# A change to a kernel

A Trainium2 kernel in raw Bass. Each change is traced through the code before it is run; then its result is given, and at the end why.

## The inputs

From the reference program:

~~~python
kernel_name = 'mk_seq_postln_d1_jaxref_r8_7c0e26'
_drawn_inputs = setup_inputs
def setup_inputs(seed: int=0):
    np.random.seed(seed)
    _w = jnp.asarray
    def _L0_attn_setup():
        import jax, jax.numpy as jnp
        import numpy as np
        B, T, D = (1, 256, 512)
        H, G = (32, 8)
        HD = D // H
        REP = H // G
        KV_DIM = 2 * HD * G
        key = jax.random.key(seed)
        k0, k1, k2, k3 = jax.random.split(key, 4)
        x = jax.random.normal(k0, (B, T, D), dtype=jnp.float32)
        Wq = jax.random.normal(k1, (D, D), dtype=jnp.float32) * 0.02
        Wkv = jax.random.normal(k2, (D, KV_DIM), dtype=jnp.float32) * 0.02
        Wo = jax.random.normal(k3, (D, D), dtype=jnp.float32) * 0.02
        bo = jnp.zeros((D,), dtype=jnp.float32)
        return {'x': x, 'Wq': Wq, 'Wkv': Wkv, 'Wo': Wo, 'bo': bo}
    _L0_attn_in = _L0_attn_setup()
    def _L0_ffn_setup():
        import jax, jax.numpy as jnp
        import numpy as np
        B_, S, D_IN, D_OUT = (4, 256, 512, 512)
        N, RANK, ALPHA = (8, 16, 32)
        SCALE = ALPHA / RANK
        key = jax.random.key(seed)
        kx, ka, kb, kw, kbias = jax.random.split(key, 5)
        x = jax.random.normal(kx, (B_, S, D_IN), dtype=jnp.float32)
        lora_A = jax.random.normal(ka, (N, RANK, D_IN), dtype=jnp.float32) * (1.0 / np.sqrt(D_IN))
        lora_B = jax.random.normal(kb, (N, D_OUT, RANK), dtype=jnp.float32) * (1.0 / np.sqrt(RANK))
        W = jax.random.normal(kw, (D_OUT, D_IN), dtype=jnp.float32) * (1.0 / np.sqrt(D_IN))
        bias = jax.random.normal(kbias, (D_OUT,), dtype=jnp.float32) * 0.01
        lora_weights = jnp.full((N,), 1.0 / N, dtype=jnp.float32)
        return {'x': x, 'lora_A': lora_A, 'lora_B': lora_B, 'W': W, 'bias': bias, 'lora_weights': lora_weights}
    _L0_ffn_in = _L0_ffn_setup()
    _d = {'L0_attn_x': _L0_attn_in['x'], 'L0_attn_Wq': _L0_attn_in['Wq'], 'L0_attn_Wkv': _L0_attn_in['Wkv'], 'L0_attn_Wo': _L0_attn_in['Wo'], 'L0_attn_bo': _L0_attn_in['bo'], 'L0_ffn_lora_A': _L0_ffn_in['lora_A'], 'L0_ffn_lora_B': _L0_ffn_in['lora_B'], 'L0_ffn_W': _L0_ffn_in['W'], 'L0_ffn_bias': _L0_ffn_in['bias'], 'L0_ffn_lora_weights': _L0_ffn_in['lora_weights']}
    _x0 = _d['L0_attn_x']
    _d['L0_attn_x'] = jax.random.normal(jax.random.fold_in(jax.random.key(seed), 1), (1, 1024, 512), dtype=_x0.dtype)
    del _x0
    return _d
def setup_inputs(seed=0):
    import zlib
    import numpy as np
    out = dict(_drawn_inputs(seed))
    spreads = {'L0_attn_bo': (0.0, 0.1), 'L0_ffn_lora_weights': (0.125, 0.2)}
    factors = {'L0_attn_Wq': 8.0, 'L0_attn_Wkv': 3.362, 'L0_attn_Wo': 3.759, 'L0_ffn_bias': 8.0}
    for name, (base, spread) in spreads.items():
        noise = np.random.default_rng([zlib.crc32(name.encode()), seed]).standard_normal(out[name].shape)
        drawn = base * np.exp(spread * noise) if base else spread * noise
        out[name] = jnp.asarray(drawn.astype(out[name].dtype))
    for name, factor in factors.items():
        out[name] = (out[name] * factor).astype(out[name].dtype)
    return out
~~~

## The kernel

This version passes the check below. Parts that the changes do not touch are left out, as marked.

~~~python
import numpy as np
import concourse.bass as bass
from concourse import mybir
from contextlib import ExitStack
F32 = mybir.dt.float32
F32R = mybir.dt.float32r
BF16 = mybir.dt.bfloat16
ACT = mybir.ActivationFunctionType
ALU = mybir.AluOpType
AX = mybir.AxisListType.X
P = 128
LOWEST = -3.0e38
# ... lines 13 to 15 left out
def postln_kernel(nc, x, wq, wkv, wo, bo, lora_a, lora_b, w, bias, lora_w, xt, out):
    _, T, D = x.shape
    N_LORA, RANK, _ = lora_a.shape
    HD = 16
    H = D // HD
    G = wkv.shape[2] // HD
    REP = H // G
    NC = D // P
    NT = T // P
    HT = T // 2
    TB = HT // P
    KD = G * HD
    HC = P // HD
# ... lines 29 to 31 left out
    NPART = 3
    ROWS = 6 * HD
    NROW = ROWS + NPART
    NU = 2 * G
    CYCLES = [(u, s, p) for u in range(NU) for s in range(2) for p in range(2 * (u // G) + s + 1)]
    FIRST = [CYCLES.index((u, 0, 0)) for u in range(NU)]
    NCYC = len(CYCLES)
    LEAD = 3
    SLOTS = 5
    NP_BUF = 3
    def half_of(u):
        return u // G
    HQ = HT // 2
# ... lines 45 to 61 left out
    CHUNKS = []
    for u in range(NU):
        for qb in range(TB):
# ... lines 65 to 67 left out
    UNIT_CHUNKS = [sum(1 for ch in CHUNKS if ch[0] < u) for u in range(NU + 1)]
    def chunk_cost(ch):
        _, qb, own, heads = ch
# ... lines 71 to 74 left out
    for ch in CHUNKS:
        COST.append(COST[-1] + chunk_cost(ch))
    def rows_cycle(u):
        return (FIRST[u] - (LEAD if u > 1 else 2)) if u else -1
    ROWS_AT = {rows_cycle(u): u for u in range(1, NU)}
# ... lines 80 to 91 stand in the diff
    BLOCK_CYCLES = 2 * (2 + 1 + 4)
    BY_ACT = ("V", "VT")
    PROJ = [j for j in JOBS if j[0] in ("K", "Q")]
    PROJ_A = sum(1 for j in JOBS[:NJOB_A] if j in PROJ)
    def chunks_of_job(n, part):
        before, due = PLAN_A[n - 1][1] if n else 0, PLAN_A[n][1]
        a, b = (before + (max(before, due) - before) * p // 3 for p in (part, part + 1))
        return range(a, b)
    def nth(job, kinds):
        return sum(1 for j in JOBS[:JOB[job] + 1] if j[0] in kinds)
# ... lines 102 to 108 stand in the diff
        FILL[FIRST[G] + BLOCK_CYCLES * b + at] = job
    assert len(FILL) == len(LATER + STEPS) and max(FILL) < NCYC - 2 and not set(FILL) & set(ROWS_AT)
# ... lines 111 to 130 stand in the diff
    def dve_time(c):
        return DVE_FILL[FILL[c - 1][0]] if c - 1 in FILL else 0
    def level(chunks, cycles):
        total = COST[chunks[-1] + 1] - COST[chunks[0]]
# ... lines 135 to 158 left out
    PV_BANK, MISC = 6, 7
    def place_banks():
# ... lines 161 to 181 left out
        for cyc in range(NCYC):
            if cyc > until:
                held = None
            for j, lot in enumerate(chunks_of_cycle(cyc)):
                for n in lot:
                    take_chunk(n, [bank for bank in oldest if bank != held][0])
                if cyc in FILL and j == (0 if FILL[cyc][0] in LONG else 1):
                    held, until = take_misc(FILL[cyc], cyc)
# ... lines 190 to 196 stand in the diff
            ("T2", 3), ("WO", 2), ("T3", 0), ("WO", 3), ("T3", 1), ("FF", 0), ("T3", 2), ("FF", 1), ("T3", 3),
            ("FF", 2), ("FF", 3)]
    TAIL_ACT = [("T2", 0), ("T2", 1), ("T2", 2), ("N1", 0), ("T2", 3), ("N1", 1), ("T3", 0), ("N1", 2), ("T3", 1),
                ("N1", 3), ("T3", 2), ("N2", 0), ("T3", 3), ("N2", 1), ("N2", 2)]
# ... lines 201 to 207 left out
    def tail_bank(kind, i, k=0):
# ... lines 209 to 212 left out
    with ctx:
        def sb(name, shape, dt=F32):
            return ctx.enter_context(nc.sbuf_tensor(name, shape, dt))
        def sem(name):
            return ctx.enter_context(nc.semaphore(name))
# ... lines 218 to 222 left out
        XT = sb("XT", [P, 2, NC, T], F32R)
        WE = XT[:, 0, :, 0:D]
        WEL = XT[:, 1, :, 0:D]
        CT = XT[:, :, :, D:D + 2 * P].rearrange("p a c (b t) -> p b a c t", b=2)
        X1T = XT[:, :, :, D + 2 * P:D + 4 * P].rearrange("p a c (b t) -> p b a c t", b=2)
        WQ = sb("WQ", [P, 2, NC, D + 2 * KD], F32R)
        QS = sb("QS", [P, SLOTS, REP, HT], BF16)
        KS = sb("KS", [P, G, T], BF16)
        VX = sb("VX", [P, NT, G, 2 * HD])
        PB = sb("PB", [P, NP_BUF, REP, HT])
        parts = sb("parts", [P, 2, NPART, HT], BF16)
        bias_bc = sb("bias_bc", [P, D])
        ident = sb("ident", [P, P])
        ident_bf = sb("ident_bf", [P, P], BF16)
        mask = sb("mask", [P, HT], BF16)
# ... lines 238 to 243 stand in the diff
        NM2 = sb("NM2", [P, 2, TB, REP])
        NMP = sb("NMP", [P, 2, TB, NPART, REP], BF16)
        NMR = sb("NMR", [P, 2, HT], BF16)
        stats = sb("stats", [P, 4, 6])
# ... lines 248 to 262 left out
        def Y(n):
            return TC[:, 8, :] if n < 2 * TB else RAW[:, n % 4, :]
        norm_order = [(kind, b) for c, (kind, b, _) in FILL.items() if kind in ("WO", "FF")]
        norm_order += [(kind, B0 + i) for kind, i in TAIL if kind in ("WO", "FF")]
        NORM = {job: n for n, job in enumerate(norm_order)}
        PS = ctx.enter_context(nc.psum_tensor("PS", [P, 8, 512], F32))
        scr_q = nc.dram_tensor("scr_q", (2, NC, NPART, P, HT), BF16).ap()
# ... lines 270 to 276 stand in the diff
        wk_in, wq_in, ab_in, w_in, wo_in, bo_in = (sem(n) for n in (
            "wk_in", "wq_in", "ab_in", "w_in", "wo_in", "bo_in"))
        wq_rest_in, wv_in = sem("wq_rest_in"), sem("wv_in")
        consts = sem("consts")
# ... lines 281 to 287 left out
        wq_high, wq_split = sem("wq_high"), sem("wq_split")
        b_scaled = sem("b_scaled")
        wo_high, wo_split = sem("wo_high"), sem("wo_split")
# ... lines 291 to 297 stand in the diff
        max_read = sem("max_read")
        nm_ready = sem("nm_ready")
        nm_parts = sem("nm_parts")
        nm_turned = sem("nm_turned")
        nm_rows = sem("nm_rows")
        nm_in = sem("nm_in")
# ... lines 304 to 321 left out
        def freed(job):
            kind, b, _ = job
            if kind == "rows":
                return nm_rows, b + 1
            if kind in ("T1a", "T1b"):
                return ctx_ready, 2 * b + (2 if kind == "T1b" else 1)
            if kind in ("T2", "WO", "T3", "FF"):
                return {"T2": ct_ready, "WO": y1_read, "T3": x1t_ready, "FF": y2_read}[kind], b + 1
            if kind in BY_ACT:
                return v_read, nth(job, BY_ACT)
            return job_freed, nth(job, DVE_KINDS)
# ... lines 333 to 342 stand in the diff
            return wq_raw[:, :, k * P:(k + 1) * P]
        x_v = x.rearrange("a (h b p) d -> (a h) p b d", h=2, p=P)
        out_v = out.rearrange("a (b p) d -> (a b) p d", p=P)
        block = ctx.enter_context(nc.Block())
        @block.sync
        def _(sp):
            def load_turned(h):
                half = slice(h * HT, (h + 1) * HT)
                for c in range(NC):
                    sp.dma_start(XR[:, c, half], xt[c * P:(c + 1) * P, half]).then_inc(x_in[h][c], 16)
# ... lines 353 to 358 left out
            def parts_to_dram(n):
                kind, h, c = PROJ[n]
                sp.wait_ge(parts_ready, n + 1)
# ... lines 362 to 366 left out
            def load_keys(h, groups, landed):
                parts_landed(PROJ.index(("K", h, 0)))
                src = scr_k[h].rearrange("a (d g) t -> a d g t", g=G)[:, :, groups, :]
                for k, a in enumerate((0, 0, 0, 1, 1, 2)):
                    sp.dma_start(KS[k * HD:(k + 1) * HD, groups, h * HT:(h + 1) * HT], src[a]).then_inc(landed, 16)
            def load_queries(u):
                h, g = divmod(u, G)
                slot = u % SLOTS
                c, j0 = divmod(g * REP, HC)
                if u >= SLOTS:
                    sp.wait_ge(scores, SCORE_BANKS[FIRST[u - SLOTS + 1]])
                parts_landed(PROJ.index(("Q", h, c)))
                row = 0
                for run in (3, 2, 1):
                    sp.dma_start(QS[row:row + run * HD, slot, :, :],
                                 scr_q[h, c, 0:run].rearrange("a (d j) t -> (a d) j t", j=HC)[:, j0:j0 + REP, :])\
                        .then_inc(qs_in[slot], 16)
                    row += run * HD
            def move_maxima(u):
                sp.wait_ge(nm_rows, u + 1)
                for a in range(NPART):
                    sp.dma_start(QS[ROWS + a:ROWS + a + 1, u % SLOTS, :, :], NMR[a * REP:(a + 1) * REP, u % 2, :])\
                        .then_inc(nm_in, 16)
# ... lines 390 to 410 stand in the diff
                if cyc in WO_AT:
                    c = slice(2 * WO_AT.index(cyc), 2 * WO_AT.index(cyc) + 2)
                    sp.dma_start(wo_raw[:, c, :], wo.rearrange("(c p) n -> p c n", p=P)[:, c, :]).then_inc(wo_in, 16)
                if cyc == LORA_AT:
# ... lines 415 to 419 left out
                if cyc in X_AT:
                    for c in range(2 * NC):
                        sp.wait_ge(*x_split(c // NC, c % NC))
                    for b in range(2 * X_AT.index(cyc), 2 * X_AT.index(cyc) + 2):
                        sp.dma_start(X[:, b, :], x_v[b // TB][:, b % TB, :]).then_inc(x_back, 16)
                if cyc in W_AT:
                    sp.wait_ge(wq_split, NC)
# ... lines 427 to 441 left out
        def _(pool):
            step = [0]
            def link(ins):
                step[0] += 1
                ins.then_inc(pool_step, 1)
                pool.wait_ge(pool_step, step[0])
            def constant(ins, n):
                ins.then_inc(consts, 1)
                pool.wait_ge(consts, n)
            def low_part(n):
                pool.wait_ge(rest_split, n + 1)
                s = n % 2
                nc.gpsimd.tensor_tensor(parts[:, s, 2, :], rest[:, s, :], parts[:, s, 1, :], ALU.subtract)\
                    .then_inc(parts_ready, 1)
# ... lines 456 to 467 left out
                                        ALU.subtract).then_inc(wq_split, 1)
            def x_low_half(h, c):
                half = slice(h * HT, (h + 1) * HT)
# ... lines 471 to 476 stand in the diff
            nc.gpsimd.tensor_tensor(WQ[:, 1, :, D + KD:D + 2 * KD], wv_raw,
                                    WQ[:, 0, :, D + KD:D + 2 * KD].bitcast(F32), ALU.subtract).then_inc(wv_split, 1)
# ... lines 479 to 487 stand in the diff
                nc.gpsimd.tensor_tensor(WEL[:, c, :], w_raw[:, c, :], WE[:, c, :].bitcast(F32), ALU.subtract)\
                    .then_inc(we_split, 1)
            def residual_input(b):
# ... lines 491 to 496 left out
                nc.gpsimd.tensor_tensor(WQ[:, 1, c, 0:D], wo_raw[:, c, :], WQ[:, 0, c, 0:D].bitcast(F32),
                                        ALU.subtract).then_inc(wo_split, 1)
            def split_maxima(u):
# ... lines 500 to 506 stand in the diff
                link(nc.gpsimd.tensor_copy(NMP[:, par, :, 1, :], NM2[:, par, :, :]))
                nc.gpsimd.tensor_tensor(NMP[:, par, :, 2, :], NM2[:, par, :, :], NMP[:, par, :, 1, :],
                                        ALU.subtract).then_inc(nm_parts, 1)
# ... lines 510 to 549 left out
        def _(act):
            def act_job(n):
                kind, h, c = JOBS[n]
                if kind == "WE":
                    act.wait_ge(*freed(JOBS[n]))
                    nc.scalar.activation(WE[:, c, :], w_raw[:, c, :], ACT.Copy).then_inc(we_high, 1)
                    return
                act.wait_ge(job_done, n + 1)
                if kind == "V":
                    nc.scalar.activation(vT, job_bank(n), ACT.Copy).then_inc(v_read, 1)
                elif kind == "VT":
                    nc.scalar.activation(VX[:, h * TB:(h + 1) * TB, :, 0:HD],
                                         job_bank(n).rearrange("p (b g d) -> p b g d", b=TB, d=HD), ACT.Copy)\
                        .then_inc(v_read, 1)
                else:
# ... lines 565 to 581 stand in the diff
                    act.wait_ge(we_split, NC)
                if u >= G + 4:
                    act.wait_ge(wo_split, NC)
                cols = slice(s * HQ, (s + 1) * HQ)
                nc.scalar.activation(RAW[:, u, cols], PS[:, PV_BANK, cols], ACT.Copy).then_inc(raw_out, 1)
            def context_high(b, bank):
# ... lines 588 to 590 left out
                nc.scalar.activation(CT[:, b % 2, 0, :, :], blocks(PS[:, bank, :]), ACT.Copy).then_inc(ct_hi, 1)
            def x1_high(b, bank):
# ... lines 593 to 595 left out
                nc.scalar.activation(X1T[:, b % 2, 0, :, :], blocks(PS[:, bank, :]), ACT.Copy).then_inc(x1_hi, 1)
            def scaled(result, n, ready):
                s = slice(n % 4, n % 4 + 1)
                act.wait_ge(ln_root, n + 1)
                nc.scalar.activation(result, Y(n), ACT.Identity, bias=shift[:, s], scale=rstd[:, s])                    .then_inc(ready, 1)
# ... lines 601 to 609 left out
            def wq_high_half(k):
                act.wait_ge(wq_rest_in if k else wq_in, 16)
                nc.scalar.activation(wq_part(0, k), wq_part_raw(k), ACT.Copy).then_inc(wq_high, 1)
            def wo_high_half(c):
                act.wait_ge(wo_in, 32)
                act.wait_ge(job_done, JOB[("Q", 1, NC - 1)] + 1)
                nc.scalar.activation(WQ[:, 0, c, 0:D], wo_raw[:, c, :], ACT.Copy).then_inc(wo_high, 1)
            def x_high_half(h, c):
                half = slice(h * HT, (h + 1) * HT)
                act.wait_ge(x_in[h][c], 16)
                nc.scalar.activation(XT[:, 0, c, half], XR[:, c, half], ACT.Copy).then_inc(x_high, 1)
            act.wait_ge(wk_in, 16)
            nc.scalar.activation(WQ[:, 0, :, D:D + KD], wk_raw, ACT.Copy).then_inc(wk_high, 1)
            for c in range(NC):
                x_high_half(0, c)
# ... lines 625 to 643 stand in the diff
                if cyc - 2 in LAST_OF:
                    evacuate(*LAST_OF[cyc - 2])
                for k in range(len(pieces(cyc))):
                    e = SCORE_BANKS[cyc] + k
                    act.wait_ge(scores, e + 1)
                    nc.scalar.activation(PB[:, cyc % NP_BUF, k, :], PS[:, score_bank(e), :], ACT.Exp, scale=SCALE)\
                        .then_inc(probs, 1)
                    kind, b, _ = FILL.get(cyc - 2, ("", 0, 0))
                    if k == 0 and kind == "WO":
                        first_norm(b)
# ... lines 654 to 660 stand in the diff
                if FILL.get(cyc - 1) in PROJ:
                    middle_part(PROJ.index(FILL[cyc - 1]))
                if kind == "T2":
                    context_high(b, MISC_BANK[job])
                if kind == "T3":
# ... lines 666 to 681 left out
        def _(dve):
            step = [0]
            def link(ins):
                step[0] += 1
                ins.then_inc(dve_step, 1)
                dve.wait_ge(dve_step, step[0])
            def chunk_max(n):
                u, qb, own, heads = CHUNKS[n]
# ... lines 690 to 693 left out
                if not own:
                    nc.vector.tensor_reduce(part[:, j0:j1, 0:1], bank, AX, ALU.max).then_inc(max_read, 1)
# ... lines 696 to 698 left out
                if n >= 2:
                    dve.wait_ge(max_read, n - 1)
                for j in heads:
                    last = nc.vector.tensor_tensor_reduce(
# ... lines 703 to 705 left out
                last.then_inc(max_read, 1)
                if n + 1 == UNIT_CHUNKS[u + 1]:
                    finish_maxima(u)
            def finish_maxima(u):
                par = u % 2
                dve.wait_ge(max_read, UNIT_CHUNKS[u + 1])
                if u >= 2:
                    dve.wait_ge(nm_parts, u - 1)
# ... lines 714 to 722 left out
                nc.vector.tensor_tensor(NMP[:, par, :, 2, :], NM2[:, par, :, :], NMP[:, par, :, 1, :],
                                        ALU.subtract).then_inc(nm_parts, 1)
            def dve_job(n):
# ... lines 726 to 732 left out
                else:
                    dve.wait_ge(act_copied, nth(JOBS[n], HIGH_KINDS))
                if kind in ("K", "Q"):
# ... lines 736 to 739 left out
                    if m < 2:
                        dve.wait_ge(rest_split, m + 1)
                        dve.wait_ge(*freed(JOBS[n]))
                        nc.vector.tensor_tensor(parts[:, s, 2, :], rest[:, s, :], parts[:, s, 1, :], ALU.subtract)\
                            .then_inc(parts_ready, 1)
                else:
                    nc.vector.tensor_tensor(w_raw[:, c, :], bank, w_raw[:, c, :], ALU.add).then_inc(job_freed, 1)
            def normalise_context(b, k, bank):
# ... lines 748 to 753 left out
                nc.vector.tensor_tensor(CTX[b % 2][:, k * D // 2:(k + 1) * D // 2].rearrange("p (h d) -> p h d", d=HD),
                                        heads[:, :, 0:HD], rec[:, n % 4, :].unsqueeze(2)
                                        .broadcast_to([P, H // 2, HD]), ALU.mult).then_inc(ctx_ready, 1)
# ... lines 757 to 765 left out
            def y_free(n):
                m = n - 1 if n < 2 * TB else n - 4
                if m >= 0 and (n < 2 * TB or m >= 2 * TB):
                    dve.wait_ge(x1_ready, sum(1 for kind, _ in norm_order[:m + 1] if kind == "WO"))
                    dve.wait_ge(out_ready, sum(1 for kind, _ in norm_order[:m + 1] if kind == "FF"))
            def moments(n):
                s = n % 4
                for read, count in zip((y1_read, y2_read), residuals):
                    if count:
                        dve.wait_ge(read, count)
# ... lines 776 to 786 left out
            def first_residual(b, bank):
# ... lines 788 to 791 left out
                nc.vector.tensor_tensor(Y(n), PS[:, bank, :], X[:, b, :], ALU.add).then_inc(y1_read, 1)
                residuals[0] += 1
            def second_residual(b, bank):
# ... lines 795 to 798 left out
                nc.vector.tensor_tensor(Y(n), PS[:, bank, :], X1B[b % 2], ALU.add).then_inc(y2_read, 1)
                residuals[1] += 1
            def x_low_half(h, c):
                half = slice(h * HT, (h + 1) * HT)
                dve.wait_ge(x_high, h * NC + c + 1)
                nc.vector.tensor_tensor(XT[:, 1, c, half], XR[:, c, half], XT[:, 0, c, half].bitcast(F32),
                                        ALU.subtract).then_inc(x_split(h, c)[0], 1)
            nc.vector.memset(Z[:, :], 0.0).then_inc(zeros, 1)
            dve.wait_ge(wk_high, 1)
            nc.vector.tensor_tensor(WQ[:, 1, :, D:D + KD], wk_raw, WQ[:, 0, :, D:D + KD].bitcast(F32), ALU.subtract)\
                .then_inc(wk_split, 1)
            for c in range(NC):
                x_low_half(0, c)
# ... lines 812 to 828 stand in the diff
                    normalise_context(b, int(kind == "T1b"), MISC_BANK[job])
                if kind == "WO":
                    first_residual(b, MISC_BANK[job])
                if kind == "FF":
                    second_residual(b, MISC_BANK[job])
# ... lines 834 to 859 left out
        def _(pe):
            def was_read(user):
                if user in FREED_BY_JOB:
                    pe.wait_ge(*freed(user))
                elif user is not None:
                    pe.wait_ge(max_read, user + 1)
            def chunk_scores(n):
# ... lines 867 to 876 stand in the diff
                width = (qb + 1) * P if own else HT
                k0 = h * HT if own else 0
                was_read(CHUNK_BEHIND[n])
                for k, j in enumerate(heads):
                    last = nc.tensor.matmul(PS[:, CHUNK_BANK[n], k * width:(k + 1) * width],
                                            QS[0:ROWS, u % SLOTS, j, qb * P:(qb + 1) * P],
                                            KS[0:ROWS, g, k0:k0 + width], start=True, stop=True)
                last.then_inc(max_scores, 1)
            def turn_maxima(u):
                was_read(MISC_BEHIND["rows", u, 0])
                pe.wait_ge(nm_parts, u + 1)
                for qb in range(TB):
                    last = nc.tensor.matmul(PS[0:NPART * REP, MISC_BANK["rows", u, 0], qb * P:(qb + 1) * P],
# ... lines 890 to 895 stand in the diff
                terms = [(c, a, b) for c in range(NC) for a, b in ((0, 0), (0, 1), (1, 0))]
                for k in share(part, parts, len(terms)):
                    c, a, b = terms[k]
                    if ready is not None and (a, b) == (0, 0):
                        pe.wait_ge(*ready(c))
                    last = nc.tensor.matmul(bank, lhs(a, c), rhs(b, c), start=(k == 0), stop=(k == len(terms) - 1))
                return last
            def pe_job(n, part, parts=3):
# ... lines 904 to 906 left out
                if part == 0:
                    if n >= NJOB_A:
                        was_read(MISC_BEHIND[JOBS[n]])
                    elif n >= RING:
                        pe.wait_ge(*freed(JOBS[n - RING]))
                if kind in ("K", "V", "Q"):
                    if part == 0:
                        pe.wait_ge(*{"K": (wk_split, 1), "V": (wv_split, 1), "Q": (wq_split, c + 1)}[kind])
# ... lines 915 to 918 left out
                    last = halves(bank, lambda a, cc: WQ[:, a, cc, col:col + P],
                                  lambda a, cc: XT[:, a, cc, half], part, parts,
                                  (lambda cc: x_split(h, cc)) if kind == "K" else None)
                elif kind == "VT":
                    if part == 0:
                        pe.wait_ge(*freed(("V", h, 0)))
                    for b in share(part, parts, TB):
                        last = nc.tensor.transpose(bank[:, b * P:(b + 1) * P], vT[:, b * P:(b + 1) * P], ident[:, :])
                elif kind == "WE":
                    if part == parts - 1:
                        pe.wait_ge(b_scaled, 1)
                        last = nc.tensor.matmul(bank, a_raw[:, c * P:(c + 1) * P], bT, start=True, stop=True)
                if part == parts - 1:
                    last.then_inc(job_done, 1)
            def pe_step(kind, b, bank, part, parts=3):
                h, qb = divmod(b, TB)
                bank = PS[:, bank, :]
                if kind in ("T1a", "T1b"):
                    g0 = 4 * int(kind == "T1b")
                    if part == 0:
                        pe.wait_ge(raw_out, 2 * (h * G + g0 + 3) + qb // 2 + 1)
                    for g in share(part, parts, 4):
                        last = nc.tensor.transpose(bank[:, g * P:(g + 1) * P],
                                                   RAW[:, h * G + g0 + g, qb * P:(qb + 1) * P], ident[:, :])
                    done = t1_done
                elif kind in ("T2", "T3"):
                    if part == 0:
                        pe.wait_ge(*((ctx_ready, 2 * b + 2) if kind == "T2" else (x1_ready, b + 1)))
                    src = (CTX if kind == "T2" else X1)[b % 2]
                    for c in share(part, parts, NC):
                        last = nc.tensor.transpose(bank[:, c * P:(c + 1) * P], src[:, c * P:(c + 1) * P],
                                                   ident[:, :])
                    done = t2_done if kind == "T2" else t3_done
                elif kind == "WO":
                    if part == 0:
                        pe.wait_ge(ct_ready, b + 1)
                        pe.wait_ge(wo_split, NC)
                    last = halves(bank, lambda a, c: CT[:, b % 2, a, c, :], lambda a, c: WQ[:, a, c, 0:D],
                                  part, parts)
                    done = wo_done
                else:
                    if part == 0:
                        pe.wait_ge(x1t_ready, b + 1)
                        pe.wait_ge(we_split, NC)
                    last = halves(bank, lambda a, c: X1T[:, b % 2, a, c, :],
                                  lambda a, c: (WEL if a else WE)[:, c, :], part, parts)
# ... lines 965 to 973 stand in the diff
            for n in range(NJOB_A):
                for part in range(3):
# ... lines 976 to 985 stand in the diff
                if cyc not in FILL:
                    return
                kind, b, _ = job = FILL[cyc]
                long = kind in LONG
                if not long and head % 2 == 0:
                    return
                part, parts = (head, REP) if long else (head // 2, 2)
# ... lines 993 to 998 left out
            def accumulate(cyc):
# ... lines 1000 to 1003 left out
                if cyc == 0:
                    pe.wait_ge(*freed(FIRST_BEHIND[PV_BANK]))
                if p == 0 and u + s:
                    pe.wait_ge(raw_out, 2 * u + s)
                for k, (i, heads, skip) in enumerate(pieces(cyc)):
                    width = HQ - skip
                    for n, j in enumerate(heads):
                        last = nc.tensor.matmul(PS[32 * j:32 * j + 32, PV_BANK, s * HQ + skip:(s + 1) * HQ],
# ... lines 1012 to 1014 left out
                last.then_inc(pv_done, 1)
            def piece_scores(cyc, k):
# ... lines 1017 to 1020 left out
                if e < ST_BANKS:
                    pe.wait_ge(*freed(FIRST_BEHIND[score_bank(e)]))
                elif WIDE <= e < WIDE + MAX_BANKS:
                    pe.wait_ge(max_read, len(CHUNKS))
# ... lines 1025 to 1028 left out
                elif e >= ST_BANKS:
                    pe.wait_ge(probs, e - ST_BANKS + 1)
                nc.tensor.matmul(PS[:, score_bank(e), :], KS[0:NROW, u % G, kb * P:(kb + 1) * P],
                                 QS[0:NROW, u % SLOTS, heads[0]:heads[-1] + 1, s * HQ + skip:(s + 1) * HQ],
# ... lines 1033 to 1042 stand in the diff
                    if j < len(pieces(cyc)):
                        piece_scores(cyc, j)
                    filler(cyc, j)
                if cyc:
# ... lines 1047 to 1049 left out
            pe.wait_ge(max_read, len(CHUNKS))
            pe.wait_ge(probs, SCORE_BANKS[NCYC - 1])
            pe.wait_ge(*freed(MISC_ORDER[-1]))
            for n, (kind, i) in enumerate(TAIL):
# ... lines 1054 to 1064 left out
                if kind in ("T2", "T3") and i >= 2:
                    pe.wait_ge(*freed((kind, b - 2, 0)))
                if kind == "T3" and i < 2:
                    pe.wait_ge(*freed(("T2", b + 2, 0)))
                if kind == "WO" and i >= 2:
                    pe.wait_ge(*freed((kind, b - 2, 0)))
# ... lines 1071 to 1077 left out
def kernel(**inputs):
# ... lines 1079 to 1094 left out
    for name in _INS:
        a = _np.ascontiguousarray(laid[name])
        arrays[f"in_{name}_dram"] = a
        args.append(nc.dram_tensor(f"in_{name}_dram", a.shape, _mybir.dt.from_np(a.dtype), kind="ExternalInput").ap())
    for i, (shape, dtype) in enumerate(_OUTS):
        dt = _mybir.dt.from_np(_np.dtype(dtype))
        args.append(nc.dram_tensor(f"out_{i}_dram", shape, dt, kind="ExternalOutput").ap())
# ... lines 1102 to 1105 left out
~~~

## The check

Each version is built for the chip and then run in the instruction-level simulator with its race detector on. The run must end, and the outputs must be finite and agree with the reference within bounds. A version can fail by a data race, a semaphore race, a deadlock, NaN or inf, wrong values, a read of memory that it has not written, or a refusal by the build. The simulator fills memory that was never written with NaN and refuses most reads of bytes that still belong to an earlier tile. The race detector takes semaphore waits and drains, with what follows from them, as order. Queue order serves between TensorE's matmuls and transposes, except in the row-tile case below; on another engine it does not order a compute instruction's write after an earlier compute instruction's read, whatever the distance. It also counts as data races, when nothing orders them, two engines on one PSUM bank and 32-partition quadrant, reads included; two matmuls from different row tiles of one tiling mode into one bank and quadrant; and two Pool instructions in which different Q7 cores both read or both write the same 16 partitions, the cores being counted from each operand's start partition. A wait on an engine's compute instruction covers its earlier compute instructions. Most reads of SBUF or PSUM bytes last written under another tensor's name are refused, padding included.

## Change 1, to the kernel above

~~~diff
--- before.py
+++ after.py
@@ -80,12 +80,12 @@
     SCORE_BANKS = [0]
     for c in range(NCYC):
         SCORE_BANKS.append(SCORE_BANKS[-1] + len(pieces(c)))
-    PLAN_A = [(("K", 0, 0), 0), (("Q", 0, 0), 0), (("V", 0, 0), 0), (("Q", 0, 1), 0), (("VT", 0, 0), 0)]
-    PLAN_A += [(("Q", 0, 2), 2), (("K", 1, 0), 7), (("V", 1, 0), 11), (("Q", 0, 3), 14), (("VT", 1, 0), 16)]
+    PLAN_A = [(("K", 0, 0), 0), (("Q", 0, 0), 0), (("V", 0, 0), 0), (("Q", 0, 1), 4), (("VT", 0, 0), 5),
+              (("Q", 0, 2), 12), (("K", 1, 0), 16)]
     JOBS = [job for job, _ in PLAN_A]
     NJOB_A = len(JOBS)
-    ROWS0_AFTER = JOBS.index(("V", 1, 0))
-    LATER = [("Q", 1, c) for c in range(NC)] + [("WE", 0, c) for c in range(NC)]
+    LATER = [("Q", 0, 3), ("V", 1, 0), ("Q", 1, 0), ("VT", 1, 0), ("Q", 1, 1), ("WE", 0, 0), ("Q", 1, 2),
+             ("WE", 0, 1), ("Q", 1, 3), ("WE", 0, 2), ("WE", 0, 3)]
     JOBS += LATER
     JOB = {job: n for n, job in enumerate(JOBS)}
     RING = 4
@@ -102,7 +102,7 @@
     DVE_KINDS = ("K", "Q", "WE")
     HIGH_KINDS = ("K", "Q")
     STEPS = [(kind, b, 0) for b in range(TB) for kind in ("T1a", "T1b", "T2", "WO", "T3", "FF")]
-    FILL = dict(zip((2, 5, 8, 11, 13, 14, 16, 17), LATER))
+    FILL = dict(zip((2, 4, 5, 7, 8, 10, 11, 13, 14, 16, 17), LATER))
     for n, job in enumerate(STEPS):
         b, k = divmod(n, 6)
         at = ((0, 2, 5, 7, 10, 13) if b < TB - 1 else (0, 1, 3, 6, 9, 11))[k]
@@ -111,20 +111,20 @@
     assert list(FILL) == sorted(FILL)
     POOL_AT = {c + 1: [("low", PROJ.index(job))] for c, job in FILL.items() if job in PROJ}
     for b in range(TB):
-        POOL_AT.setdefault((22, 23, 24, 25)[b], []).append(("x", b))
-        POOL_AT.setdefault(3 * b + 14, []).append(("wo", b))
-        POOL_AT.setdefault((26, 29, 30, 31)[b], []).append(("x", TB + b))
+        POOL_AT.setdefault((19, 22, 24, 25)[b], []).append(("x", b))
+        POOL_AT.setdefault((16, 19, 22, 24)[b], []).append(("wo", b))
+        POOL_AT.setdefault((29, 29, 31, 32)[b], []).append(("x", TB + b))
         c = [c for c, job in FILL.items() if job == ("WO", b, 0)][0] + 2
         while on_diagonal(c):
             c += 1
         POOL_AT.setdefault(c, []).append(("bias", b))
-    WO_AT, LORA_AT, W_AT, SCALE_AT, X_AT = (1, 2), 4, (5, 7), 10, (8, 10, 13, 16)
+    WO_AT, LORA_AT, W_AT, SCALE_AT, X_AT = (1, 2), 3, (5, 7), 8, (8, 10, 13, 16)
     for c, job in FILL.items():
         if job[0] == "WE":
             POOL_AT.setdefault(c + 3, []).append(("we", job[2]))
-    WO_HIGH_AT = [3 * c + 13 for c in range(NC)]
-    PE_FILL = {"T1a": 520, "T1b": 520, "T2": 520, "T3": 520, "WE": 480}
-    DVE_FILL = {"T1a": 700, "T1b": 700, "T2": 600, "T3": 600, "WE": 700, "Q": 950, "WO": 1850, "FF": 1850}
+    WO_HIGH_AT = [15, 18, 21, 23]
+    PE_FILL = {"T1a": 520, "T1b": 520, "T2": 520, "T3": 520, "WE": 480, "VT": 300}
+    DVE_FILL = {"T1a": 700, "T1b": 700, "T2": 600, "T3": 600, "WE": 700, "Q": 950, "V": 0, "VT": 0, "WO": 1850, "FF": 1850}
     def pe_time(c):
         kind = FILL[c][0] if c in FILL else None
         return HT * len(pieces(c)) * (1 + 1.1) / 2.4 + (PE_FILL.get(kind, 2600) if kind else 0)
@@ -190,7 +190,8 @@
             if cyc in ROWS_AT:
                 held, until = take_misc(("rows", ROWS_AT[cyc], 0), cyc)
         return chunk_bank, chunk_behind, misc_bank, misc_behind
-    LONG = ("Q", "WO", "FF")
+    LONG = ("Q", "V", "WO", "FF")
+    DIRECT_BANKS = (0, 1, MISC, 2)
     CHUNK_BANK, CHUNK_BEHIND, MISC_BANK, MISC_BEHIND = place_banks()
     B0 = TB
     TAIL = [("T1", 0), ("T1", 1), ("T2", 0), ("T2", 1), ("T1", 2), ("WO", 0), ("T1", 3), ("T2", 2), ("WO", 1),
@@ -238,6 +239,9 @@
         Z = sb("Z", [P, HT], BF16)
         scrap = sb("scrap", [P, 2, HT], BF16)
         coef = sb("coef", [P, 1])
+        SEL = PB[:, NP_BUF - 1, :, :].rearrange("p j t -> p (j t)")[:, 0:(REP + 1) * NPART * ROWS // 2]
+        SELS = SEL.bitcast(BF16).rearrange("p (j a r) -> p j a r", j=REP + 1, a=NPART)
+        SEL_Q, SEL_K = SELS[:, 0:REP, :, :], SELS[:, REP, :, :]
         XR = X[:, :, :].rearrange("p b d -> p (b d)").rearrange("p (c t) -> p c t", c=NC)
         MX = sb("MX", [P, 2, TB, REP, 2])
         NM = sb("NM", [P, 2, TB, REP])
@@ -270,7 +274,7 @@
         scr_k = nc.dram_tensor("scr_k", (2, NPART, KD, HT), BF16).ap()
         zeros = sem("zeros")
         x_high = sem("x_high")
-        x_low = [sem(f"x_low{n}") for n in ("0", "1_dve", "1_pool")]
+        x_low = [sem(f"x_low{h}") for h in range(2)]
         x_back = sem("x_back")
         we_high, we_split = sem("we_high"), sem("we_split")
         x_in = [[sem(f"x_in{h}{c}") for c in range(NC)] for h in range(2)]
@@ -291,7 +295,10 @@
         rest_split = sem("rest_split")
         parts_ready = sem("parts_ready")
         parts_out = [sem(f"parts_out{b}") for b in range(2)]
-        ks_first = sem("ks_first")
+        sel_ready = sem("sel_ready")
+        moved = sem("moved")
+        moved_act, moved_dve = sem("moved_act"), sem("moved_dve")
+        first_row, odd_rows = sem("first_row"), sem("odd_rows")
         ks_in = [sem(f"ks_in{h}") for h in range(2)]
         qs_in = [sem(f"qs_in{s}") for s in range(SLOTS)]
         max_scores = sem("max_scores")
@@ -333,10 +340,12 @@
         MISC_ORDER = [("rows", 0, 0)] + [FILL[c] if c in FILL else ("rows", ROWS_AT[c], 0)
                                          for c in range(NCYC) if c in FILL or c in ROWS_AT]
         FREED_BY_JOB = set(MISC_ORDER)
+        def rows_turned(u):
+            return REP + u
         def blocks(bank):
             return bank.rearrange("p (c t) -> p c t", c=NC)
         def x_split(h, c):
-            return (x_low[0], c + 1) if h == 0 else (x_low[1 + c // 2], c % 2 + 1)
+            return x_low[h], c + 1
         def wq_part(half, k):
             return WQ[:, half, :, k * P:(k + 1) * P]
         def wq_part_raw(k):
@@ -390,21 +399,16 @@
             def store(b):
                 sp.wait_ge(out_ready, b + 1)
                 sp.dma_start(out_v[b], OUT[b % 2]).then_inc(out_done[b % 2], 16)
+            load_turned(1)
             for n in range(PROJ_A):
-                if JOB[PROJ[n]] == ROWS0_AFTER + 1:
-                    move_maxima(0)
                 parts_to_dram(n)
-                if n == 0:
-                    load_turned(1)
                 if n == 1:
-                    load_keys(0, slice(0, 2), ks_first)
-                    load_queries(0)
                     load_queries(1)
-                    load_keys(0, slice(2, G), ks_in[0])
-                if n == 3:
+                    load_keys(0, slice(1, G), ks_in[0])
+                if n == 2:
                     load_queries(2)
                     load_queries(3)
-                if n == 4:
+                if n == 3:
                     load_queries(4)
             load_keys(1, slice(0, G), ks_in[1])
             for cyc, (u, s, p) in enumerate(CYCLES):
@@ -471,6 +475,16 @@
                 pool.wait_ge(x_high, h * NC + c + 1)
                 nc.gpsimd.tensor_tensor(XT[:, 1, c, half], XR[:, c, half], XT[:, 0, c, half].bitcast(F32),
                                         ALU.subtract).then_inc(x_split(h, c)[0], 1)
+            heads_of = ident_bf[:, :].rearrange("p (d j) -> p j d", j=HC)[:, 0:REP, :]
+            keys_of = ident_bf[:, :].rearrange("p (d g) -> p g d", g=G)[:, 0, :]
+            link(nc.gpsimd.memset(SEL, 0.0))
+            for a, runs in enumerate(((0, 1, 2), (3, 4), (5,))):
+                for k in runs:
+                    nc.gpsimd.tensor_copy(SEL_K[:, a, k * HD:(k + 1) * HD], keys_of).then_inc(sel_ready, 1)
+            for a, runs in enumerate(((0, 3, 5), (1, 4), (2,))):
+                for k in runs:
+                    nc.gpsimd.tensor_copy(SEL_Q[:, :, a, k * HD:(k + 1) * HD], heads_of).then_inc(sel_ready, 1)
+            pool.wait_ge(sel_ready, 12)
             constant(nc.gpsimd.memset(KS[ROWS:NROW, :, :].rearrange("p g t -> p (g t)").bitcast(F32), ONE_ONE), 5)
             constant(nc.gpsimd.memset(VX[:, :, :, HD:2 * HD], 1.0), 6)
             pool.wait_ge(wv_high, 1)
@@ -479,9 +493,11 @@
             wq_low(1)
             wq_low(2)
             wq_low(3)
-            x_low_half(1, 2)
-            x_low_half(1, 3)
-            for n in range(2, PROJ_A):
+            for c in range(NC):
+                x_low_half(1, c)
+                if c == 1:
+                    low_part(2)
+            for n in range(3, PROJ_A):
                 low_part(n)
             def split_w(c):
                 pool.wait_ge(we_high, c + 1)
@@ -500,7 +516,7 @@
                 par = u % 2
                 pool.wait_ge(nm_ready, u + 1)
                 if u >= 2:
-                    pool.wait_ge(nm_turned, u - 1)
+                    pool.wait_ge(nm_turned, rows_turned(u - 2))
                 link(nc.gpsimd.tensor_copy(NMP[:, par, :, 0, :], NM[:, par, :, :]))
                 link(nc.gpsimd.tensor_tensor(NM2[:, par, :, :], NM[:, par, :, :], NMP[:, par, :, 0, :],
                                              ALU.subtract))
@@ -565,17 +581,29 @@
                     m = PROJ.index((kind, h, c))
                     if m >= 2:
                         act.wait_ge(parts_out[m % 2], 16 * (m // 2))
+                    if m in (2, 3):
+                        act.wait_ge(moved, 1 + REP * (m - 2))
                     nc.scalar.activation(parts[:, m % 2, 0, :], job_bank(n), ACT.Copy).then_inc(act_copied, 1)
             def middle_part(n):
                 act.wait_ge(*freed(PROJ[n]))
                 nc.scalar.activation(parts[:, n % 2, 1, :], rest[:, n % 2, :], ACT.Copy).then_inc(rest_split, 1)
             def turn_rows(u):
-                act.wait_ge(nm_turned, u + 1)
-                if u >= 2:
-                    act.wait_ge(nm_in, 16 * NPART * (u - 1))
+                act.wait_ge(nm_turned, rows_turned(u))
+                if u >= 3:
+                    act.wait_ge(nm_in, 16 * NPART * (u - 2))
                 nc.scalar.activation(NMR[0:NPART * REP, u % 2, :], PS[0:NPART * REP, MISC_BANK["rows", u, 0], :],
                                      ACT.Copy)\
                     .then_inc(nm_rows, 1)
+            def direct_keys():
+                act.wait_ge(moved, 1)
+                nc.scalar.activation(KS[0:ROWS, 0, 0:HT], PS[0:ROWS, MISC, :], ACT.Copy).then_inc(moved_act, 1)
+            def direct_queries(j):
+                act.wait_ge(moved, 2 + j)
+                nc.scalar.activation(QS[0:ROWS, 0, j, :], PS[0:ROWS, DIRECT_BANKS[j], :], ACT.Copy).then_inc(moved_act, 1)
+            def direct_rows(j, ready):
+                act.wait_ge(nm_turned, j + 1)
+                nc.scalar.activation(QS[ROWS:NROW, 0, j, :], PS[ROWS:NROW, DIRECT_BANKS[j], :], ACT.Copy)\
+                    .then_inc(ready, 1)
             def evacuate(u, s):
                 act.wait_ge(pv_done, last_of(u, s) + 1)
                 if u >= G:
@@ -625,19 +653,29 @@
             wq_high_half(0)
             act.wait_ge(wv_in, 16)
             nc.scalar.activation(WQ[:, 0, :, D + KD:D + 2 * KD], wv_raw, ACT.Copy).then_inc(wv_high, 1)
-            for n in range(NJOB_A):
-                act_job(n)
-                if JOBS[n] in PROJ:
-                    middle_part(PROJ.index(JOBS[n]))
-                if n == 0:
-                    wq_high_half(1)
-                    wq_high_half(2)
-                if n == 1:
-                    wq_high_half(3)
-                    for c in range(NC):
-                        x_high_half(1, c)
-                if n == ROWS0_AFTER:
-                    turn_rows(0)
+            act_job(JOB["K", 0, 0])
+            middle_part(0)
+            wq_high_half(1)
+            act_job(JOB["Q", 0, 0])
+            middle_part(1)
+            direct_keys()
+            wq_high_half(2)
+            wq_high_half(3)
+            for j in (0, 2):
+                direct_queries(j)
+            act_job(JOB["V", 0, 0])
+            for c in range(NC):
+                x_high_half(1, c)
+                if c == 1:
+                    act_job(JOB["Q", 0, 1])
+                    middle_part(2)
+            act_job(JOB["VT", 0, 0])
+            act_job(JOB["Q", 0, 2])
+            middle_part(3)
+            act_job(JOB["K", 1, 0])
+            middle_part(4)
+            direct_rows(0, first_row)
+            direct_rows(2, nm_rows)
             for cyc in range(NCYC):
                 if cyc >= NP_BUF:
                     act.wait_ge(pv_done, cyc - NP_BUF + 1)
@@ -654,7 +692,7 @@
                     if k == (0 if cyc < NCYC - 1 else len(pieces(cyc)) - 1) and kind == "FF":
                         second_norm(b)
                 kind, b, _ = job = FILL.get(cyc, ("", 0, 0))
-                if job in PROJ:
+                if job in PROJ or kind in BY_ACT:
                     act_job(JOB[job])
                 if FILL.get(cyc - 2, ("",))[0] == "WE":
                     act_job(JOB[FILL[cyc - 2]])
@@ -812,17 +850,20 @@
             dve.wait_ge(wq_high, 1)
             nc.vector.tensor_tensor(wq_part(1, 0), wq_part_raw(0), wq_part(0, 0).bitcast(F32), ALU.subtract)\
                 .then_inc(wq_split, 1)
+            dve.wait_ge(consts, 3)
             for n in range(NJOB_A):
                 for part in range(3):
                     if part == 2:
                         dve_job(n)
                     for k in chunks_of_job(n, part):
-                        if k == 0:
-                            dve.wait_ge(consts, 3)
                         chunk_max(k)
-                if n == 1:
-                    x_low_half(1, 0)
-                    x_low_half(1, 1)
+                if JOBS[n] == ("V", 0, 0):
+                    for j in (1, 3):
+                        dve.wait_ge(moved, 2 + j)
+                        nc.vector.tensor_copy(QS[0:ROWS, 0, j, :], PS[0:ROWS, DIRECT_BANKS[j], :]).then_inc(moved_dve, 1)
+            for j in (1, 3):
+                dve.wait_ge(nm_turned, j + 1)
+                nc.vector.tensor_copy(QS[ROWS:NROW, 0, j, :], PS[ROWS:NROW, DIRECT_BANKS[j], :]).then_inc(odd_rows, 1)
             for cyc in range(NCYC):
                 kind, b, _ = job = FILL.get(cyc - 1, ("", 0, 0))
                 if kind in ("T1a", "T1b"):
@@ -867,10 +908,12 @@
                 u, qb, own, heads = CHUNKS[n]
                 h, g = divmod(u, G)
                 if n == UNIT_CHUNKS[u]:
-                    pe.wait_ge(qs_in[u % SLOTS], 48 * (u // SLOTS + 1))
                     if u == 0:
-                        pe.wait_ge(ks_first, 96)
-                    if u == 2:
+                        pe.wait_ge(moved_act, 1 + REP // 2)
+                        pe.wait_ge(moved_dve, REP // 2)
+                    else:
+                        pe.wait_ge(qs_in[u % SLOTS], 48 * (u // SLOTS + (u % SLOTS > 0)))
+                    if u == 1:
                         pe.wait_ge(ks_in[0], 96)
                     if u == G:
                         pe.wait_ge(ks_in[1], 96)
@@ -890,6 +933,29 @@
                                             NMP[:, u % 2, qb, :, :].rearrange("p a j -> p (a j)"),
                                             ident_bf[:, :], start=True, stop=True)
                 last.then_inc(nm_turned, 1)
+            def direct(lhs, slot, bank):
+                for a in range(NPART):
+                    last = nc.tensor.matmul(PS[0:ROWS, bank, :], lhs[:, a, :], parts[:, slot, a, :],
+                                            start=(a == 0), stop=(a == NPART - 1))
+                last.then_inc(moved, 1)
+            def direct_keys():
+                pe.wait_ge(parts_ready, 1)
+                pe.wait_ge(sel_ready, 12)
+                direct(SEL_K, 0, MISC)
+            def direct_queries():
+                pe.wait_ge(parts_ready, 2)
+                for j in range(REP):
+                    if DIRECT_BANKS[j] == MISC:
+                        pe.wait_ge(moved_act, 1)
+                    direct(SEL_Q[:, j, :, :], 1, DIRECT_BANKS[j])
+            def direct_rows():
+                pe.wait_ge(nm_parts, 1)
+                pe.wait_ge(max_read, UNIT_CHUNKS[1])
+                for j in range(REP):
+                    for qb in range(TB):
+                        last = nc.tensor.matmul(PS[ROWS:NROW, DIRECT_BANKS[j], qb * P:(qb + 1) * P],
+                                                NMP[:, 0, qb, :, j], ident_bf[:, :], start=True, stop=True)
+                    last.then_inc(nm_turned, 1)
             def share(part, parts, count):
                 return range(count * part // parts, count * (part + 1) // parts)
             def halves(bank, lhs, rhs, part, parts, ready=None):
@@ -965,9 +1031,9 @@
                     done = ffn_done
                 if part == parts - 1:
                     last.then_inc(done, 1)
-            def run_idle(count):
+            def run_idle(count, bank=MISC):
                 for _ in range(count):
-                    nc.tensor.matmul(PS[:, MISC, :], Z[:, 0:P], Z[:, :], start=True, stop=True)
+                    nc.tensor.matmul(PS[:, bank, :], Z[:, 0:P], Z[:, :], start=True, stop=True)
             pe.wait_ge(zeros, 1)
             run_idle(9)
             pe.wait_ge(consts, 1)
@@ -976,10 +1042,11 @@
                     pe_job(n, part)
                     for k in chunks_of_job(n, part):
                         chunk_scores(k)
-                if n == 0:
-                    run_idle(4)
-                if n == ROWS0_AFTER:
-                    turn_maxima(0)
+                if JOBS[n] == ("Q", 0, 0):
+                    direct_keys()
+                if JOBS[n] == ("V", 0, 0):
+                    direct_queries()
+            direct_rows()
             pe.wait_ge(consts, 6)
             FIRST_BEHIND = {3 + n % RING: JOBS[n] for n in range(NJOB_A - RING, NJOB_A)}
             def filler(cyc, head):
@@ -1033,10 +1100,13 @@
                                  start=True, stop=True).then_inc(scores, 1)
             for cyc, (u, _, _) in enumerate(CYCLES):
                 if cyc == 0:
+                    pe.wait_ge(*freed(FIRST_BEHIND[PV_BANK]))
+                    run_idle(3, PV_BANK)
+                    pe.wait_ge(first_row, 1)
                     pe.wait_ge(nm_rows, 1)
-                    run_idle(4)
-                if cyc == FIRST[u]:
-                    pe.wait_ge(nm_in, 16 * NPART * (u + 1))
+                    pe.wait_ge(odd_rows, REP // 2)
+                elif cyc == FIRST[u]:
+                    pe.wait_ge(nm_in, 16 * NPART * u)
                 for j, lot in enumerate(chunks_of_cycle(cyc)):
                     for n in lot:
                         chunk_scores(n)
~~~

### Trace

1. Hunks in order.
 - PLAN_A, LATER: seven jobs in phase A, dues 0,0,0,4,5,12,16; four jobs move to FILL.
 - FILL, POOL_AT, LORA_AT, SCALE_AT, WO_HIGH_AT, PE_FILL and DVE_FILL: timing places.
 - LONG gains V; DIRECT_BANKS = (0, 1, 7, 2).
 - SEL: a view of PB slot 2.
 - x_low becomes two semaphores; sel_ready, moved, moved_act, moved_dve, first_row and odd_rows are new; ks_first goes.
 - rows_turned(u) = 4 + u.
 - SP: move_maxima(0), the first key load and load_queries(0) go.
 - Pool: SEL is built, all of x_low_half(1, c) runs here, low_part(2) moves.
 - ACT: waits on moved, direct copies, the job list written out.
 - DVE: direct copies for heads 1 and 3.
 - PE: chunk waits, direct_keys, direct_queries, direct_rows, the wait at cycle 0.

2. SEL size and content. HD=16, G=8, REP=4, ROWS=96, HT=512. PB slot 2 has 2048 fp32 per partition; SEL takes 5·3·96/2 = 720, which is 1440 bf16, as the rearrange needs. For keys, the DMA order (0,0,0,1,1,2) gives part 0 to runs 0–2, part 1 to runs 3–4 and part 2 to run 5; `((0, 1, 2), (3, 4), (5,))` agrees. For queries, runs (3,2,1) give parts 0,1,2,0,1,0; `((0, 3, 5), (1, 4), (2,))` agrees.

3. Does SEL get overwritten while PE reads it? ACT writes PB slot 2 first at cycle 2, after `act.wait_ge(scores, e + 1)`. Those score matmuls follow the direct matmuls on PE, and a wait on an engine's compute instruction covers its earlier compute instructions. The Pool writes reach PE through `pe.wait_ge(sel_ready, 12)`, 6 key and 6 query copies, the full total. The KS memset starts at partition 96, so another core is counted; `pool.wait_ge(sel_ready, 12)` stands in front of it.

4. Does the direct chain for unit 0 stall? PE issues direct_keys after Q00 and waits parts_ready 1 from DVE job 0. moved becomes 1, ACT copies KS group 0, moved_act becomes 1. PE runs V00, then the queries: head 0 in bank 0, head 1 in bank 1, head 2 in bank 7 after moved_act 1, head 3 in bank 2; moved reaches 5. ACT copies heads 0 and 2 (moved_act 3), DVE heads 1 and 3 (moved_dve 2). Chunk 0, inside Q01, waits for exactly 3 and 2, so no chunk lands on a bank still being copied. ACT waits only for moved 2 and 4 before V00's act_job, and PE needs no V00 evacuation to issue these. No cycle appears.

5. parts reuse. Slot 0 is rewritten by ACT for m=2 after moved ≥ 1, slot 1 for m=3 after moved ≥ 5. Both are the PE's last direct reads of that slot.

6. Counters. nm_turned: direct_rows adds 4, then turn_maxima(1) gives 5 = rows_turned(1). nm_rows: direct_rows(2, nm_rows) gives 1, turn_rows(1) gives 2, and move_maxima(1) waits 2. nm_in: FIRST[1] waits 48, FIRST[2] waits 96. NMR: turn_rows(3) reuses slot 1 after 48. qs_in: slot 0 first loads for u=5, wait 48·(1+0); slot 1 at u=6 waits 48·2. These all agree.

7. direct_rows, operands. lhsT is NMP[:, 0, qb, :, j], 128×3; the output is partitions 96–98, columns of 128, in banks 0, 1, 7, 2. Copies go to QS[96:99, 0, j]. Partition starts match.

8. direct_rows, order. Its waits are `pe.wait_ge(nm_parts, 1)` and `pe.wait_ge(max_read, UNIT_CHUNKS[1])`. How many chunks has PE issued by then? It runs after the loop over NJOB_A, so 16: K10 has before=12 and due=16, parts giving chunk 12, chunk 13, then chunks 14 and 15.

9. How large is UNIT_CHUNKS[1]? The lines that build CHUNKS are partly left out, but the old PE program called turn_maxima(0) after V10 with only 11 chunks issued, and that waits nm_parts 1, which needs every chunk of unit 0. So UNIT_CHUNKS[1] is at most 11. Widths 128, 256, 384 and 512 in banks of 512 give 1+2+4+4 = 11. Chunks 11 to 15 belong to unit 1.

10. Which banks hold them? take_chunk's placement is left out. Phase A jobs hold 3 + n%4, that is 3 to 6, and MISC is 7, so chunks are left with 0, 1 and 2. With three banks, chunk 15 can be written only after chunk 12 was read (`was_read(CHUNK_BEHIND[n])`, max_read ≥ 13). Chunks 13, 14 and 15 then fill all three banks with no established read.

11. Does anything else put DVE's reads of 13 to 15 before direct_rows? nm_parts 1 follows chunk 10. max_read ≥ 11 is weaker than the 13 already known. On DVE, chunks 14 and 15 come in part 2 after `dve_job(n)` for K10, which waits for ACT's copy of a job PE has just ended. K10's freed wait concerns V00, read by ACT. No line holds PE.

12. Consequence. PE issues chunk 15's matmuls and then start=True matmuls to PS[96:99] in banks 0, 1 and 2. chunk_max(15) reads all 128 partitions of its bank after max_scores. The write and the read share bytes in quadrant 3, and share bank and quadrant in any case. The Trainium skill's PSUM page says a TensorE write and a VectorE read on one bank × quadrant at once is a PSUM_COLLISION. If the write comes first, the maxima of chunk 15 are also taken from the wrong rows.

13. The remaining places. Cycle 0 waits first_row 1, nm_rows 1 and odd_rows 2 before new chunks are issued, so copies out of banks 0, 1, 7, 2 are covered. run_idle on PV_BANK follows its freed wait. x_low[1] now has one incrementing engine, Pool, in order.

14. Ranking. One fault stands: direct_rows' writes to banks 0–2 are unordered with DVE's reads of chunks 13–15. It precedes any output, so a data race between PE and DVE is forecast before wrong numbers could be compared. The unseen placement lines are the remaining doubt.

Verdict before the run: it fails with a data race (chance of passing: 6 in 100).

### Result

The version failed with a data race.

~~~text
PsumBankConflict: PSUM bank conflict (core 0): PE WRITE(PS) and the earlier DVE READ(PS) both use PSUM bank 1, partitions 96-127, and nothing orders them: the earlier instruction is DVE instruction #67 and engine PE is only synchronized with DVE instructions through #64.
Prior Instruction I-1922 : DVE TENSOR_TENSOR_REDUCE_ADD_MAX out=[dt.bfloat16@scrap_set+768:[[1024, 128], [1, 256]], dt.float32@MX_set+47:[[64, 128], [1, 1]]] in=[dt.float32@PS_set+768:[[4096, 128], [1, 256]], dt.bfloat16@mask_set+256:[[512, 128], [1, 256]], -300000000000000000000000000000000000000, 1] isa_opcode=174 verify=True op_name=TENSOR_TENSOR_REDUCE_ADD_MAX rd1_en=True subdim=0 shape=CustomDveShape.TTSS imm2=0.0 row=1 perf_max=0 stateful=False 
Current Instruction I-3257 :  PE Matmult out=[dt.float32@PS_set+393728:[[4096, 3], [1, 128]]] in=[dt.bfloat16@ident_bf_set:[[128, 128], [1, 128]], dt.bfloat16@NMP_set+1:[[96, 128], [4, 3]]] start_tensor_calc=True stop_tensor_calc=True tile_size=(128, 32) tile_position=(0, 96) 
~~~

## Trying a fix

Step 12 found it: in `direct_rows`, PE I-3257 writes head 1's rows (`NMP_set+1`) into bank 1, partitions 96-98. DVE I-1922, instruction #67, reads that bank for unit 1. The wait for `UNIT_CHUNKS[1]` gives order only through #64; all 16 issued chunks need covering.

~~~diff
--- before.py
+++ after.py
@@ -951,5 +951,5 @@
             def direct_rows():
                 pe.wait_ge(nm_parts, 1)
-                pe.wait_ge(max_read, UNIT_CHUNKS[1])
+                pe.wait_ge(max_read, PLAN_A[-1][1])
                 for j in range(REP):
                     for qb in range(TB):
~~~

`PLAN_A[-1][1]` is 16, the number of chunks that PE has issued and DVE reads before its own wait on `nm_turned`. Each chunk raises `max_read` once, so every read of banks 0, 1 and 2 is covered and no wait cycle appears. No semaphore or space is added. The main risk is a second fault behind this one, in the moved V and VT jobs or in buffers whose lines are left out. Chance of passing: 80 in 100.

The patched version passed the check.

The patched version passed (not run on a chip), which confirms the missing wait but not where #64 comes from. The cause is wrong in "gives order only through #64": that wait ends at chunk 10, before chunks 11 and 12, so #64 likely comes from the wait for `max_read` ≥ 13 that step 10 names. The patch cures the fault. It also orders head 2's write to bank 7, which needs no such wait if, as step 10 has it from left-out placement lines, no chunk is placed there.

## Why change 1 failed

Two engines on one PSUM bank and 32-partition quadrant need an order between them. The check's rules say so, as does the Trainium skill's PSUM page, by which a collision on trn2 raises status 1004 and mostly corrupts the colliding read. Before the change, `turn_maxima(0)` wrote the bank that `MISC_BANK` gives it; the lines that place it are left out. `direct_rows` writes fixed banks, and its own `max_read` wait does not cover chunks 13 to 15. A chip run overlapping these accesses is harmed (not run).

The trace in hindsight. The forecast was right. Steps 8 to 11 decided it. The message shows chunk 13 in bank 1; step 12 worked the case of chunk 15, which no run shows.

False: step 1, "four jobs move to FILL"; three do, Q03, V10 and VT10 (ten phase A jobs become seven, `LATER` grows from 8 to 11). Step 4, "ACT waits only for moved 2 and 4"; `direct_keys` also waits for `moved` 1, and `wq_high_half` for its load; the no-stall conclusion stands.

Steps 9 and 10 rested on left-out chunk and placement lines; the result confirms bank 1 for chunk 13. The patched version ran to its end, so the new direct chain does not stall.

To carry over. When a change reuses PSUM banks behind a count of reads, count the chunks already issued to those banks at that point; if a schedule table has issued more than the count covers, the later reads are unordered with new writes to the same bank and quadrant, unless another wait covers them.
